# A change to a kernel

A Trainium2 kernel in raw Bass. Each change is traced through the code before it is run; then its result is given, and at the end why.

## The inputs

From the reference program:

~~~python
kernel_name = 'mk_recurrent_d1_jaxref_r8_f4af7a'
~~~

The reference program's inputs, by name, type and shape:

~~~text
L0_attn_x: float32 [4, 256, 512]
L0_attn_wq: float32 [512, 4096]
L0_attn_wk: float32 [512, 1024]
L0_attn_wv: float32 [512, 1024]
L0_attn_wo: float32 [4096, 512]
L0_ffn_w1: int32 [5504, 64]
L0_ffn_s1: float32 [11008]
L0_ffn_w2: int32 [5504, 64]
L0_ffn_s2: float32 [11008]
L0_ffn_w3: int32 [5504, 64]
L0_ffn_s3: float32 [11008]
~~~

## The kernel

This version passes the check below. Parts that the changes do not touch are left out, as marked.

~~~python
from contextlib import ExitStack
from functools import partial
import numpy as np
import concourse.bass as bass
from concourse import mybir
B, SEQ, D = 4, 256, 512
HD, NQ, NKV = 128, 32, 8
GH = NQ // NKV
HALF = HD // 2
F = 1376
GROUP = 64
P = 128
TOK = B * SEQ
NT = TOK // P
DT = D // P
IT = 512
FT = -(-F // P)
# ... lines 18 to 25 left out
RING = CHUNKS
VH = NKV * HD // 2
# ... lines 28 to 32 left out
def build(nc, x, wq, wk, wv, wo, w13, s13, w2, s2, const, shifts, out):
# ... lines 34 to 39 left out
    vals_v = nc.dram_tensor("vals", (TOK, NKV * HD), f32, kind="Internal").ap().rearrange("(t p) n -> p t n", p=P)
    ctx = ExitStack()
    with ctx:
        def sb(name, shape, dt, at=ctx):
            return at.enter_context(nc.sbuf_tensor(name, shape, dt))
        def sem(name):
            return ctx.enter_context(nc.semaphore(name))
        gate = sb("gate", [P, NT, D], f32)
# ... lines 48 to 51 left out
        raw = sb("raw", [P, RING, D], f32)
        wih = sb("wih", [P, 5, DT, P], f32r)
        wil = sb("wil", [P, 5, DT, P], f32r)
        xh = sb("xh", [P, DT, TOK], f32r)
        xl = sb("xl", [P, DT, TOK], f32r)
        main = ctx.enter_context(ExitStack())
        ffn = ctx.enter_context(ExitStack())
        W13h = sb("W13h", [P, 2, 2, DT, P], f32r, ffn)
        W13l = sb("W13l", [P, 2, 2, DT, P], f32r, ffn)
        pk = sb("pk", [P, 2, 2, PK], i32, ffn)
        sc = sb("sc", [P, 2, 2, PK], f32, ffn)
        nib = sb("nib", [P, 2, PK], i32, ffn)
        W13 = sb("W13", [P, 2, PK], f32, ffn)
        act_h = sb("act_h", [P, 2, IT], f32, ffn)
        pk2 = sb("pk2", [P, 2, D], i32, ffn)
        sc2 = sb("sc2", [P, 2, D], f32, ffn)
        nib2 = sb("nib2", [P, D], i32, ffn)
# ... lines 69 to 74 stand in the diff
        early = ffn.enter_context(ExitStack())
        xn = sb("xn", [P, NT, D], f32, early)
        wvh = sb("wvh", [P, 2, DT, VH], f32r, early)
        wvl = sb("wvl", [P, 2, DT, VH], f32r, early)
        stage = sb("stage", [P, 4, VH], f32, early)
        early.close()
        hh = sb("hh", [P, 4, TOK], f32r, ffn)
        hl = sb("hl", [P, 4, TOK], f32r, ffn)
        W2h = sb("W2h", [P, W2R, D], f32r, ffn)
        W2l = sb("W2l", [P, W2R, D], f32r, ffn)
        ffn.close()
# ... lines 86 to 89 left out
        q = sb("q", [P, GH, IT], f32, main)
        qh = sb("qh", [P, GH, 2, P], f32r, main)
        ql = sb("ql", [P, GH, 2, P], f32r, main)
        probs = sb("probs", [P, 2 * GH, 2 * P], f32, main)
# ... lines 94 to 96 left out
        pace = sb("pace", [P, 4 * GH], f32, main)
        nmx = sb("nmx", [P, 2 * GH, 2], f32, main)
        rsum = sb("rsum", [P, 2 * GH, 2], f32, main)
        rinv = sb("rinv", [P, 2 * GH, 2], f32, main)
        ph = sb("ph", [P, 3, GH * P], f32r, main)
        pl = sb("pl", [P, 3, GH * P], f32r, main)
        oh = sb("oh", [P, 4, GH, P], f32r, main)
        woh = sb("woh", [P, GH, D], f32r, main)
        ol = sb("ol", [P, 4, GH, P], f32r, main)
        wol = sb("wol", [P, GH, D], f32r, main)
        acc = sb("acc", [P, NT, D], f32, main)
        bank = [ctx.enter_context(nc.psum_tensor(f"bank{i}", [P, 512], f32)) for i in range(8)]
        S_B, PJ_B, T_B, O_B = bank[0:2], bank[2:4], bank[4:6], bank[6:8]
        X_B = (0, 1, 6, 7, 0, 1, 6, 7)
        F_B = (7, 6, 1, 0)
        const_in, id_in, shift_in, out_done = sem("const_in"), sem("id_in"), sem("shift_in"), sem("out_done")
        x_in = [sem(f"x_in{i}") for i in range(NT)]
        w13_in = [[sem(f"w13_in{i}{m}") for m in range(2)] for i in range(2)]
        w2_in = [sem(f"w2_in{i}") for i in range(2)]
        raw_in = [sem(f"raw_in{i}") for i in range(RING)]
        stats_done, mv_done, ln_small, std_done = (
            sem("stats_done"), sem("mv_done"), sem("ln_small"), sem("std_done"))
        wvh_done, wvl_first, wvl_done, vu_ps = sem("wvh_done"), sem("wvl_first"), sem("wvl_done"), sem("vu_ps")
        v_even, v_odd = sem("v_even"), sem("v_odd")
        v_kept = [sem(f"v_kept{i}") for i in range(4)]
        v_in = [sem(f"v_in{i}") for i in range(2)]
        xn_here, xn_done, xT_ps, xh_done, xl_done = sem("xn_here"), sem("xn_done"), sem("xT_ps"), sem("xh_done"), sem("xl_done")
        nib_done, W13_done, W13h_done, W13l_first, W13l_done = (
# ... lines 125 to 131 stand in the diff
        scores_ps, merged, masked, exp_done, rinv_done, probs_done = (
            sem("scores_ps"), sem("merged"), sem("masked"), sem("exp_done"), sem("rinv_done"), sem("probs_done"))
        proj_ps, cos_done, swapped, sin_done, rope_done = (
            sem("proj_ps"), sem("cos_done"), sem("swapped"), sem("sin_done"), sem("rope_done"))
        khq_done, klq_done = sem("khq_done"), sem("klq_done")
        vh_done, vl_done, kept = sem("vh_done"), sem("vl_done"), sem("kept")
        pT_ps, ph_done, pl_done = sem("pT_ps"), sem("ph_done"), sem("pl_done")
        o_ps, oh_done, ol_done = sem("o_ps"), sem("oh_done"), sem("ol_done")
        y_ps, acc_done = sem("y_ps"), sem("acc_done")
        wh_done, wl_done = sem("wh_done"), sem("wl_done")
        rest_mul, rest_done = sem("rest_mul"), sem("rest_done")
        final, last_final = sem("final"), sem("last_final")
        def wait(eng, s, value):
            if isinstance(value, int) and value <= 0:
                return
            eng.wait_ge(s, value)
# ... lines 148 to 153 stand in the diff
            return [i in tiles for tiles in PARTS].index(True)
        def turn(t, half):
            return 2 * t + half
        def unit(n):
# ... lines 158 to 163 stand in the diff
        def w2_slot(t):
            return W2R - 1 if t == FT - 1 else t % W2R
        def y_bank(g, bp, t):
            last = isinstance(g, int) and g == NKV - 1
            return t % 2 if last and (bp == 1 or t == 3) else (t + 1) % 2
# ... lines 169 to 178 left out
        def _(sp):
            def load_x(i):
                sp.dma_start(xn[:, i, :], x_v[:, i, :]).then_inc(x_in[i], 16)
            def load_wv(half, d):
                s = DT * half + d
                sp.dma_start(raw[:, s, :], wv[d * P:(d + 1) * P, half * VH:(half + 1) * VH]).then_inc(raw_in[s], 16)
            def load13(t, m):
                wait(sp, W13_done, 2 * t + m - 3)
                s = t % 2
                for half in range(2):
                    rows = slice(half * HALF, half * HALF + HALF)
                    sp.dma_start(pk[rows, s, m, :], w13[:, t, m, :]).then_inc(w13_in[s][m], 16)
                    sp.dma_start(sc[rows, s, m, :], s13[half, t, m:m + 1, :].to_broadcast([HALF, PK])) \
                        .then_inc(w13_in[s][m], 16)
            def load2(t):
                wait(sp, W2_done, t - 1)
                sp.dma_start(pk2[:, t % 2, :], w2[t]).then_inc(w2_in[t % 2], 16)
                sp.dma_start(sc2[:, t % 2, :], s2[t]).then_inc(w2_in[t % 2], 16)
            def keep_v(n):
                i, half = unit(n)
                if i % 2:
                    sp.wait_ge(v_odd, n // 2 + n % 2)
                else:
                    sp.wait_ge(v_even, n // 2 + 1)
                sp.dma_start(vals_v[:, i, half * VH:(half + 1) * VH], stage[:, n % 4, :]).then_inc(v_kept[n % 4], 16)
# ... lines 204 to 209 left out
            for d in range(DT):
                load_wv(1, d)
            for i in range(2, NT):
# ... lines 213 to 223 left out
            sp.dma_start(cst[:, 0:C_ID], const[:, 0:C_ID]).then_inc(const_in, 16)
            def load_in(slot, g, c):
                src = wk_v[:, :, bass.ds(g * HD, HD)] if c == 0 else \
                    wq_v[:, :, bass.ds(g * (GH * HD) + (c - 1) * HD, HD)]
                sp.dma_start(raw[:, slot, :].rearrange("p (t n) -> p t n", t=DT), src).then_inc(raw_in[slot], 16)
            def load_wo(slot, g, h):
                sp.dma_start(raw[:, slot, :], wo[bass.ds(g * (GH * HD) + h * HD, HD), :]).then_inc(raw_in[slot], 16)
            def load_v(g, bp):
# ... lines 232 to 239 stand in the diff
                load2(t - 2)
                if t == 3:
                    for c in range(5):
                        load_in(c, 0, c)
                    for h in range(GH):
# ... lines 245 to 247 left out
            sp.wait_ge(W2_done, FT)
            sp.wait_ge(hl_done, 2 * FT)
            for i in range(4):
                sp.wait_ge(v_kept[i], 16 * (VU // 4))
            for bp in range(2):
                load_v(0, bp)
            def group_loads(g, last):
                if not (isinstance(g, int) and g == 0):
                    for h in range(GH):
                        wait(sp, wl_done, wo_chunk(g, h) - RING + 1)
                        load_wo(5 + h, g, h)
                if not last:
                    load_v(g + 1, 0)
                    load_v(g + 1, 1)
                    for c in range(5):
                        wait(sp, wl_done, in_chunk(g + 1, c) - RING + 1)
                        load_in(c, g + 1, c)
            group_loads(0, False)
            with sp.Fori(1, NKV - 1) as g:
                group_loads(g, False)
            group_loads(NKV - 1, True)
            for t in range(NT):
                sp.wait_ge(wl_done, ALL_W + t - RING + 1)
                sp.dma_start(raw[:, t, :], x_v[:, t, :]).then_inc(raw_in[t], 16)
            for t in range(NT - 1):
                if t < NT - 2:
                    sp.wait_ge(final, t + 1)
                else:
                    sp.wait_ge(last_final, 1)
                sp.dma_start(out_v[:, t, :], gate[:, t, :]).then_inc(out_done, 16)
            for half in range(2):
                cols = slice(half * D // 2, (half + 1) * D // 2)
                sp.wait_ge(last_final, 2 + half)
                sp.dma_start(out_v[:, NT - 1, cols], gate[:, NT - 1, cols]).then_inc(out_done, 16)
            sp.wait_ge(out_done, 16 * (NT + 1))
        @block.gpsimd
        def _(pool):
# ... lines 285 to 289 left out
            def hid_lo(t, half):
                n = turn(t, half)
                pool.wait_ge(hh_done, n + 1)
                cols = slice(half * IT, half * IT + IT)
                nc.gpsimd.tensor_tensor(hl[:, t % 4, cols], act_h[:, n % 2, :], hh[:, t % 4, cols].bitcast(f32),
                                        ALU.subtract).then_inc(hl_done, 1)
            def w2_lo(t):
# ... lines 297 to 311 stand in the diff
            def w_lo(w, slot, hi, lo):
                pool.wait_ge(wh_done, w + 1)
                nc.gpsimd.tensor_tensor(lo, raw[:, slot, :], hi.bitcast(f32), ALU.subtract).then_inc(wl_done, 1)
            def flat(ap):
                return ap.rearrange("p t n -> p (t n)")
            def lo_in(g, c):
                w_lo(in_chunk(g, c), c, flat(wih[:, c]), flat(wil[:, c]))
            def lo_wo(g, h):
# ... lines 320 to 341 stand in the diff
            for h in range(3):
                lo_wo(0, h)
            sin_part(0, 0, 2)
            lo_wo(0, 3)
            sin_part(0, 0, 3)
            sin_part(0, 0, 4)
            sin_part(0, 1, 0)
            def near(g, bp, b):
                m = spread(keep.unsqueeze(1), P, GH, P)
                for p_, s_, out_ in ((ph, ph_done, ph), (pl, pl_done, pl)):
                    pool.wait_ge(s_, cnt(4, g, bp, 2 * b + 2))
                    wait(pool, o_ps, cnt(4, g, bp, 2 * b))
                    nc.gpsimd.tensor_tensor(out_[:, 2, :].rearrange("p (h n) -> p h n", h=GH),
                                            p_[:, 1, :].bitcast(f32).rearrange("p (h n) -> p h n", h=GH), m,
                                            ALU.mult).then_inc(kept, 1)
            def rest_product(t):
                pool.wait_ge(acc_done, 8 * (NKV - 2) + t + 1)
                pool.wait_ge(gate_done, NT)
                nc.gpsimd.tensor_tensor(acc[:, t, :], acc[:, t, :], gate[:, t, :], ALU.mult).then_inc(rest_mul, 1)
            def rest_sum(t):
                pool.wait_ge(rest_mul, t + 1)
                pool.wait_ge(raw_in[t], raw_use(t, NKV))
                nc.gpsimd.tensor_tensor(acc[:, t, :], acc[:, t, :], raw[:, t, :], ALU.add) \
                    .then_inc(rest_done, 1)
            def add_rest(t):
                pool.wait_ge(acc_done, 8 * (NKV - 1) + t + 1)
                nc.gpsimd.tensor_tensor(gate[:, t, :], gate[:, t, :], acc[:, t, :], ALU.add).then_inc(final, 1)
            def step(g, bp, last):
                ng, nbp = (g, 1) if bp == 0 else (g + 1, 0)
                w = bp == 0
                if last and bp == 1:
# ... lines 373 to 375 left out
                    for t in range(1, NT - 2):
                        add_rest(t)
                    return
                near(g, bp, 0)
                sin_part(ng, nbp, 0)
# ... lines 381 to 398 stand in the diff
                    for c in range(5):
                        lo_in(g + 1, c)
                elif isinstance(g, int) and g == NKV - 2:
                    for t in range(4):
                        rest_product(t)
                        rest_sum(t)
            def group(g, last=False):
                step(g, 0, last)
                step(g, 1, last)
            def first_step():
                near(0, 0, 0)
                sin_part(0, 1, 1)
                sin_part(0, 1, 2)
                sin_part(0, 1, 3)
                near(0, 0, 1)
                sin_part(0, 1, 4)
# ... lines 415 to 418 left out
            with pool.Fori(1, NKV - 2) as g:
                group(g)
            group(NKV - 2)
            group(NKV - 1, True)
        @block.scalar
        def _(act):
            def root(part):
                act.wait_ge(ln_small, 6 * part + 1)
                cols = slice(PARTS[part][0], PARTS[part][-1] + 1)
                nc.scalar.activation(std[:, 1, cols], std[:, 0, cols], ACT.Sqrt).then_inc(std_done, 1)
            def norm(i):
                act.wait_ge(ln_small, 6 * part_of(i) + 6)
# ... lines 431 to 443 left out
            def silu(t, half):
# ... lines 445 to 447 left out
                nc.scalar.activation(act_h[:, n % 2, :], bank[2 + 2 * (n % 2)][:, :], ACT.Silu).then_inc(silu_done, 1)
            def hid_hi(t, half):
                n = turn(t, half)
                act.wait_ge(h_done, n + 1)
                wait(act, ffn_ps, NT * (t // 2 - 1))
                nc.scalar.activation(hh[:, t % 4, half * IT:half * IT + IT], act_h[:, n % 2, :],
                                     ACT.Copy).then_inc(hh_done, 1)
            def w2_hi(t):
                act.wait_ge(W2_done, t + 1)
                wait(act, ffn_ps, NT * (t // 2 - W2R // 2 + 1))
                nc.scalar.activation(W2h[:, w2_slot(t), :], W2[:, t % 2, :], ACT.Copy).then_inc(W2h_done, 1)
            def wv_hi(half, d):
                s = DT * half + d
                act.wait_ge(raw_in[s], 16)
                nc.scalar.activation(wvh[:, half, d, :], raw[:, s, :], ACT.Copy).then_inc(wvh_done, 1)
            def v_out(pair, half):
# ... lines 464 to 467 left out
                nc.scalar.activation(stage[:, n % 4, :], bank[2 + n % 4][:, :], ACT.Copy).then_inc(v_even, 1)
            def w_hi(slot, n, hi):
                act.wait_ge(raw_in[slot], raw_use(slot, n))
                nc.scalar.activation(hi, raw[:, slot, :], ACT.Copy).then_inc(wh_done, 1)
# ... lines 472 to 476 left out
            act.wait_ge(warm_set, 1)
# ... lines 478 to 513 left out
            v_out(3, 1)
            for t in range(FT):
                silu(t, 0)
                hid_hi(t, 0)
# ... lines 518 to 527 stand in the diff
                    w13_hi(t + 2, 0)
                    w13_hi(t + 2, 1)
                if 4 <= t < 9:
                    hi_in(0, t - 4)
            def hi_wo(g, h):
                wait(act, y_ps, 8 * g)
                w_hi(5 + h, g, woh[:, h, :])
# ... lines 535 to 552 left out
            def exps(g, bp, b, h):
                s = 4 * b + h
                act.wait_ge(masked, cnt(8, g, bp, s + 1))
# ... lines 556 to 566 left out
            def p_hi(g, bp, b, r):
                act.wait_ge(pT_ps, cnt(4, g, bp, 2 * b + r + 1))
                wait(act, o_ps, cnt(4, g, bp, 2 * b))
                nc.scalar.activation(ph[:, r, :], T_B[r][:, :], ACT.Copy).then_inc(ph_done, 1)
            def o_hi(g, bp, j):
                act.wait_ge(o_ps, cnt(4, g, bp, j + 1))
                wait(act, y_ps, cnt(4, g, bp, j - 3))
                nc.scalar.activation(oh[:, j].rearrange("p h n -> p (h n)"), O_B[j % 2][:, :],
                                     ACT.Copy).then_inc(oh_done, 1)
            def gates(tiles):
                for t in tiles:
                    act.wait_ge(ffn_read, place(FT // 2, t))
                    nc.scalar.activation(gate[:, t, :], gate[:, t, :], ACT.Silu).then_inc(gate_done, 1)
# ... lines 580 to 584 left out
            act.wait_ge(ffn_ps, 5 * NT)
# ... lines 586 to 631 left out
            def step(g, bp, last):
# ... lines 633 to 636 left out
                if not more:
# ... lines 638 to 645 left out
                    for r in range(2):
                        p_hi(g, bp, 1, r)
# ... lines 648 to 650 left out
                p_hi(g, bp, 0, 0)
                p_hi(g, bp, 0, 1)
# ... lines 653 to 664 left out
                kq_hi(ng, nbp, 0)
                halves(ng, nbp, 2)
                exps(g, bp, 1, 2)
                exps(g, bp, 1, 3)
# ... lines 669 to 676 stand in the diff
                o_hi(g, bp, 3)
                exps(ng, nbp, 0, 0)
                kq_hi(ng, nbp, 4)
                exps(ng, nbp, 0, 1)
                if last:
# ... lines 682 to 685 left out
                if last:
# ... lines 687 to 693 left out
            def group(g, last=False):
                step(g, 0, last)
                step(g, 1, last)
            first_step()
            step(0, 1, False)
            with act.Fori(1, NKV - 1) as g:
                group(g)
            group(NKV - 1, True)
        @block.vector
        def _(dve):
# ... lines 704 to 706 left out
            def scales(part, between=None):
                tiles = PARTS[part]
                first, last = tiles[0], tiles[-1] + 1
# ... lines 710 to 712 left out
                dve.wait_ge(mv_done, last)
                v, r0, r, t = [std[:, n, first:last] for n in (0, 1, 2, 3)]
                nc.vector.tensor_scalar(v, mv[:, first:last, 1], EPS, None, ALU.add).then_inc(ln_small, 1)
# ... lines 716 to 718 left out
                nc.vector.reciprocal(r, r0).then_inc(ln_small, 1)
                dve.wait_ge(ln_small, 6 * part + 2)
                nc.vector.tensor_tensor(t, r, r, ALU.mult).then_inc(ln_small, 1)
                dve.wait_ge(ln_small, 6 * part + 3)
                nc.vector.scalar_tensor_tensor(out=r0, in0=t, scalar=-0.5, in1=v, op0=ALU.mult,
                                               op1=ALU.mult).then_inc(ln_small, 1)
                dve.wait_ge(ln_small, 6 * part + 4)
                nc.vector.scalar_tensor_tensor(out=t, in0=r0, scalar=1.5, in1=r, op0=ALU.add,
                                               op1=ALU.mult).then_inc(ln_small, 1)
                dve.wait_ge(ln_small, 6 * part + 5)
                nc.vector.scalar_tensor_tensor(out=v, in0=mv[:, first:last, 0], scalar=-1.0, in1=t, op0=ALU.mult,
                                               op1=ALU.mult).then_inc(ln_small, 1)
            def norm_here(i):
                dve.wait_ge(ln_small, 6 * part_of(i) + 5)
                nc.vector.tensor_scalar(xn[:, i, :], xn[:, i, :], mv[:, i, 0:1], std[:, 3, i:i + 1],
                                        ALU.subtract, ALU.mult).then_inc(xn_here, 1)
            def x_lo(i):
                dve.wait_ge(xh_done, i + 1)
                cols = slice(i * P, (i + 1) * P)
                nc.vector.tensor_tensor(xl[:, :, cols], bank[X_B[i]][:, :].rearrange("p (t n) -> p t n", t=DT),
                                        xh[:, :, cols].bitcast(f32), ALU.subtract).then_inc(xl_done, 1)
# ... lines 740 to 745 left out
            def scale13(t, m):
# ... lines 747 to 749 left out
                nc.vector.tensor_tensor(W13[:, m, :], nib[:, m, :], sc[:, t % 2, m, :], ALU.mult).then_inc(W13_done, 1)
# ... lines 751 to 758 left out
            def hid(t, half):
# ... lines 760 to 762 left out
                nc.vector.tensor_tensor(act_h[:, n % 2, :], act_h[:, n % 2, :], bank[3 + 2 * (n % 2)][:, :],
                                        ALU.mult).then_inc(h_done, 1)
            def dequant2(t):
                s = t % 2
                dve.wait_ge(w2_in[s], 32 * (t // 2 + 1))
                wait(dve, W2_done, t)
                nc.vector.tensor_tensor(nib2[:, :].rearrange("p (e j) -> p e j", j=4),
                                        pk2[:, s, :].rearrange("p (e j) -> p e j", j=4),
                                        spread(shc[:, 0:4].unsqueeze(1), P, P, 4), ALU.logical_shift_left) \
                    .then_inc(nib2_done, 1)
                dve.wait_ge(nib2_done, 2 * t + 1)
                nc.vector.tensor_scalar(nib2[:, :], nib2[:, :], 28, None, ALU.arith_shift_right) \
                    .then_inc(nib2_done, 1)
                dve.wait_ge(nib2_done, 2 * t + 2)
                wait(dve, W2l_done, t - 1)
                nc.vector.tensor_tensor(W2[:, s, :], nib2[:, :], sc2[:, s, :], ALU.mult).then_inc(W2_done, 1)
            def ffn_add(u, tiles=range(NT)):
                for i in tiles:
                    dve.wait_ge(ffn_ps, place(u, i))
                    src = bank[F_B[i % 4]][:, :]
                    if u == 0:
                        nc.vector.tensor_copy(gate[:, i, :], src).then_inc(ffn_read, 1)
                    else:
                        dve.wait_ge(ffn_read, 8 * u + (i - 7))
                        nc.vector.tensor_tensor(gate[:, i, :], gate[:, i, :], src, ALU.add).then_inc(ffn_read, 1)
            def wv_lo(half, d):
                s = DT * half + d
                dve.wait_ge(wvh_done, s + 1)
                nc.vector.tensor_tensor(wvl[:, half, d, :], raw[:, s, :], wvh[:, half, d, :].bitcast(f32),
                                        ALU.subtract).then_inc(wvl_done, 1)
            def v_step(pair, half):
# ... lines 794 to 797 left out
                nc.vector.tensor_tensor(stage[:, n % 4, :], bank[2 + n % 4][:, :], stage[:, n % 4 - 1, :],
                                        ALU.subtract).then_inc(v_odd, 1)
            nc.vector.memset(warm[:, :], 1.0).then_inc(warm_set, 1)
            stats(0)
            scales(0)
            norm_here(0)
            stats(1)
            scales(1, lambda: x_lo(0))
# ... lines 806 to 813 stand in the diff
            norm_here(2)
            v_step(0, 0)
            stats(4)
# ... lines 817 to 839 left out
            v_step(3, 1)
            for t in range(FT):
                if t + 2 < FT:
                    dequant13(t + 2, 0)
# ... lines 844 to 853 stand in the diff
                    ffn_add((t - 3) // 2, range(2))
                if t + 2 < FT:
                    w13_lo(t + 2, 0)
                if second_product:
# ... lines 858 to 860 left out
                if second_product:
                    ffn_add((t - 3) // 2, range(4, NT))
            def cos_part(g, bp, c):
# ... lines 864 to 867 left out
                nc.vector.tensor_tensor(dst.rearrange("p (b n) -> p b n", b=2),
                                        PJ_B[(5 * bp + c) % 2][:, :].rearrange("p (b n) -> p b n", b=2),
                                        spread(cos.unsqueeze(1), P, 2, SEQ), ALU.mult).then_inc(cos_done, 1)
# ... lines 871 to 878 left out
            def masking(g, bp, b, h0, heads=2):
                wait(dve, pT_ps, cnt(4, g, bp, 2 * b - 2))
                for h in range(h0, h0 + heads):
# ... lines 882 to 885 left out
                    nc.vector.copy_predicated(both, far.bitcast(i32), S_B[s % 2][:, P:2 * P]).then_inc(merged, 1)
# ... lines 887 to 892 left out
                    m.then_inc(masked, 1)
# ... lines 894 to 897 left out
            def both(g, bp, b, h0):
# ... lines 899 to 904 left out
                nc.vector.tensor_tensor(v, v, spread(w, P, 4, P), ALU.mult).then_inc(probs_done, 2)
            def p_lo(g, bp, b, r):
                dve.wait_ge(ph_done, cnt(4, g, bp, 2 * b + r + 1))
                nc.vector.tensor_tensor(pl[:, r, :], T_B[r][:, :], ph[:, r, :].bitcast(f32),
                                        ALU.subtract).then_inc(pl_done, 1)
# ... lines 910 to 913 left out
            def o_lo(g, bp, j):
                dve.wait_ge(oh_done, cnt(4, g, bp, j + 1))
                nc.vector.tensor_tensor(ol[:, j].rearrange("p h n -> p (h n)"), O_B[j % 2][:, :],
                                        oh[:, j].rearrange("p h n -> p (h n)").bitcast(f32),
                                        ALU.subtract).then_inc(ol_done, 1)
            def accumulate(g, bp, t):
                dve.wait_ge(y_ps, cnt(4, g, bp, t + 1))
                wait(dve, acc_done, cnt(4, g, bp, t - 7))
                a, o = acc[:, 4 * bp + t, :], O_B[y_bank(g, bp, t)][:, :]
                if isinstance(g, int) and g == 0:
                    nc.vector.tensor_copy(a, o).then_inc(acc_done, 1)
                else:
                    nc.vector.tensor_tensor(a, a, o, ALU.add).then_inc(acc_done, 1)
            def finish(bp, t):
                n = 4 * bp + t
                dve.wait_ge(y_ps, cnt(4, NKV - 1, bp, t + 1))
                dve.wait_ge(rest_done, n + 1)
                nc.vector.tensor_tensor(gate[:, n, :], O_B[y_bank(NKV - 1, bp, t)][:, :], gate[:, n, :], ALU.mult).then_inc(acc_done, 1)
                if n == NT - 2:
                    dve.wait_ge(acc_done, 8 * (NKV - 1) + n + 1)
                    nc.vector.tensor_tensor(gate[:, n, :], gate[:, n, :], acc[:, n, :], ALU.add) \
# ... lines 935 to 943 stand in the diff
                    dve.wait_ge(acc_done, ALL_Y + half)
                    nc.vector.tensor_tensor(gate[:, n, cols], gate[:, n, cols], acc[:, n, cols], ALU.add) \
                        .then_inc(last_final, 1)
            ffn_add(FT // 2 - 1, range(4))
            dve.wait_ge(const_in, 16)
# ... lines 949 to 951 left out
            ffn_add(FT // 2 - 1, range(6, NT))
# ... lines 953 to 967 left out
            def first_step():
# ... lines 969 to 972 left out
                p_lo(0, 0, 0, 0)
# ... lines 974 to 1003 left out
            def step(g, bp, last):
                ng, nbp = (g, 1) if bp == 0 else (g + 1, 0)
                more = not (last and bp == 1)
                if not more:
# ... lines 1008 to 1014 left out
                    p_lo(g, bp, 1, 0)
                    p_lo(g, bp, 1, 1)
# ... lines 1017 to 1023 left out
                p_lo(g, bp, 0, 0)
                p_lo(g, bp, 0, 1)
# ... lines 1026 to 1036 left out
                cos_part(ng, nbp, 3)
                kq_lo(ng, nbp, 1)
                if last:
                    finish(0, 0)
# ... lines 1041 to 1048 stand in the diff
                o_lo(g, bp, 3)
                kq_lo(ng, nbp, 3)
                masking(ng, nbp, 0, 1, 1)
                kq_lo(ng, nbp, 4)
                if last:
# ... lines 1054 to 1070 left out
            def group(g, last=False):
                step(g, 0, last)
                step(g, 1, last)
            first_step()
            step(0, 1, False)
            with dve.Fori(1, NKV - 1) as g:
# ... lines 1077 to 1079 left out
        def _(pe):
            def three(out_, pairs, ahead=None):
                n = len(pairs)
                for i, (sh, sl, mh, ml) in enumerate(pairs):
                    if ahead and i in ahead:
                        ahead[i]()
                    nc.tensor.matmul(out_, sh, mh, start=(i == 0), stop=False)
                    nc.tensor.matmul(out_, sh, ml, start=False, stop=False)
                    m = nc.tensor.matmul(out_, sl, mh, start=False, stop=(i == n - 1))
                return m
            def x_turn(i):
                if i in HERE:
                    pe.wait_ge(xn_here, HERE.index(i) + 1)
                else:
                    pe.wait_ge(xn_done, THERE.index(i) + 1)
                wait(pe, xl_done, i - 3)
                for d in range(DT):
                    m = nc.tensor.transpose(bank[X_B[i]][:, d * P:(d + 1) * P], xn[:, i, d * P:(d + 1) * P], ident)
                m.then_inc(xT_ps, 1)
            def w13_mult(t, half, m, ahead=None):
# ... lines 1100 to 1108 left out
                cols = slice(half * IT, half * IT + IT)
                three(bank[2 + 2 * (n % 2) + m][:, :],
                      [(W13h[:, s, m, d, :], W13l[:, s, m, d, :], xh[:, d, cols], xl[:, d, cols])
                       for d in range(DT)], ahead).then_inc(ab_ps, 1)
            def v_unit(n, ahead=None):
                i, half = unit(n)
                if n >= 4:
                    pe.wait_ge(v_odd if n % 2 else v_even, 2 * (n // 4) + half - 1)
                out_, cols = bank[2 + n % 4][:, :], slice(i * P, (i + 1) * P)
                pe.wait_ge(xh_done, i + 1)
# ... lines 1119 to 1136 stand in the diff
                        w13_mult(t, half, m)
            def w2_mult(u, pair, tiles=range(NT)):
                pe.wait_ge(W2l_done, 2 * u + len(pair))
                pe.wait_ge(hl_done, 4 * u + 2 * len(pair))
                for i in tiles:
                    wait(pe, ffn_read, 8 * u + (i - 3))
                    cols = slice(i * P, (i + 1) * P)
# ... lines 1144 to 1151 stand in the diff
            v_unit(0, partial(turned, 1))
            v_unit(1)
            v_unit(2)
            v_unit(3, partial(turned, 2, 3))
# ... lines 1156 to 1168 left out
            def project(g, bp, c, ahead=None):
# ... lines 1170 to 1172 left out
                cols = slice(bp * IT, bp * IT + IT)
                three(PJ_B[(5 * bp + c) % 2][:, :],
                      [(wih[:, c, d, :], wil[:, c, d, :], xh[:, d, cols], xl[:, d, cols])
                       for d in range(DT)], ahead).then_inc(proj_ps, 1)
            def scores(g, bp, b, h):
                s = 4 * b + h
                if b == 0:
                    pe.wait_ge(rope_done, cnt(5, g, bp, h + 2))
                wait(pe, masked, cnt(8, g, bp, s - 1))
                c = b * SEQ
                nc.tensor.matmul(S_B[s % 2][:, 0:P], q[:, h, c:c + P], k[:, bp, c:c + P], start=True, stop=True)
                if b == 0:
                    pe.wait_ge(klq_done, cnt(5, g, bp, h + 2))
                three(S_B[s % 2][:, P:3 * P], [(qh[:, h, b, :], ql[:, h, b, :], kh[:, bp, c:c + SEQ],
                                                kl[:, bp, c:c + SEQ])]).then_inc(scores_ps, 1)
# ... lines 1188 to 1197 left out
            def attend(g, bp, b, late=False):
                pe.wait_ge(vl_done, cnt(1, g, bp, 1))
                for t in range(2):
                    j = 2 * b + t
                    if b == 0:
                        wait(pe, acc_done, cnt(4, g, bp, t - 1 if late else 0))
                    else:
                        pe.wait_ge(ol_done, cnt(4, g, bp, t + 1))
                        if late or t:
                            pe.wait_ge(acc_done, cnt(4, g, bp, t + 1 if late else 1))
                    pe.wait_ge(pl_done, cnt(4, g, bp, 2 * b + t + 1))
                    near_h, near_l, both_h, both_l = [v[:, bp, 2 * b, :] for v in (vh, vl)] + [p_[:, t, :] for p_ in (ph, pl)]
                    nc.tensor.matmul(O_B[j % 2][:, :], near_h, both_h, start=True, stop=False)
                    nc.tensor.matmul(O_B[j % 2][:, :], near_h, both_l, start=False, stop=False)
                    m = nc.tensor.matmul(O_B[j % 2][:, :], near_l, both_h, start=False, stop=(t == 0))
                    if t:
                        step_h, step_l = [v[:, bp, 2 * b + 1, :] for v in (vh, vl)]
                        pe.wait_ge(kept, cnt(4, g, bp, 2 * b + 1))
                        nc.tensor.matmul(O_B[j % 2][:, :], step_h, ph[:, 2, :], start=False, stop=False)
                        nc.tensor.matmul(O_B[j % 2][:, :], step_l, ph[:, 2, :], start=False, stop=False)
                        pe.wait_ge(kept, cnt(4, g, bp, 2 * b + 2))
                        m = nc.tensor.matmul(O_B[j % 2][:, :], step_h, pl[:, 2, :], start=False, stop=True)
                    m.then_inc(o_ps, 1)
            def out_project(g, bp, t, ahead=None):
                n = y_bank(g, bp, t)
                if n == t % 2:
                    pe.wait_ge(ol_done, cnt(4, g, bp, t + 1))
                else:
                    pe.wait_ge(ol_done, cnt(4, g, bp, min(t + 2, 4)))
                if t == 3:
                    pe.wait_ge(acc_done, cnt(4, g, bp, 3 if isinstance(g, int) and g == NKV - 1 and bp == 0 else 2))
                if t == 2:
                    pe.wait_ge(acc_done, cnt(4, g, bp, 1))
                if bp == 0 and t == 0:
# ... lines 1232 to 1237 stand in the diff
            w2_mult(FT // 2 - 1, (0, 1), range(4, NT))
            project(0, 0, 2)
            w2_mult(FT // 2, (0,), range(4))
# ... lines 1241 to 1248 stand in the diff
            scores(0, 0, 0, 3)
            w2_mult(FT // 2, (0,), (5,))
            def first_step():
                def turned():
                    p_turn(0, 0, 0, 0)
                    p_turn(0, 0, 0, 1)
                scores(0, 0, 1, 0)
                scores(0, 0, 1, 1)
                project(0, 1, 1, {3: turned})
                project(0, 1, 2)
                pe.wait_ge(ffn_read, 6 * NT)
                attend(0, 0, 0)
                scores(0, 0, 1, 2)
                scores(0, 0, 1, 3)
                project(0, 1, 3)
                out_project(0, 0, 0)
                project(0, 1, 4, {1: lambda: p_turn(0, 0, 1, 0), 2: lambda: p_turn(0, 0, 1, 1)})
                scores(0, 1, 0, 0)
                attend(0, 0, 1)
                scores(0, 1, 0, 1)
                out_project(0, 0, 1)
                scores(0, 1, 0, 2)
                scores(0, 1, 0, 3)
                out_project(0, 0, 2)
                out_project(0, 0, 3)
            def step(g, bp, last):
# ... lines 1275 to 1277 left out
                if last and bp == 1:
                    out_project(g, 0, 3)
                    attend(g, bp, 0, True)
                    p_turn(g, bp, 1, 0)
                    p_turn(g, bp, 1, 1)
                    out_project(g, bp, 0)
# ... lines 1284 to 1290 stand in the diff
                scores(g, bp, 1, 1)
                project(ng, nbp, 1)
                attend(g, bp, 0)
                project(ng, nbp, 2)
                scores(g, bp, 1, 2)
                scores(g, bp, 1, 3)
                project(ng, nbp, 3)
                out_project(g, bp, 0)
                project(ng, nbp, 4, {1: lambda: p_turn(g, bp, 1, 0), 2: lambda: p_turn(g, bp, 1, 1)})
                scores(ng, nbp, 0, 0)
                attend(g, bp, 1)
                scores(ng, nbp, 0, 1)
                out_project(g, bp, 1)
                scores(ng, nbp, 0, 2)
                scores(ng, nbp, 0, 3)
                if last:
                    def first_two():
                        scores(ng, nbp, 1, 0)
                        scores(ng, nbp, 1, 1)
                    out_project(g, bp, 2, {2: first_two})
                    scores(ng, nbp, 1, 2)
                    scores(ng, nbp, 1, 3)
                    return
                out_project(g, bp, 2)
                out_project(g, bp, 3)
            def group(g, last=False):
                step(g, 0, last)
                step(g, 1, last)
# ... lines 1319 to 1353 left out
    half = np.concatenate([np.where(np.arange(P)[:, None] < HALF, 24, 28), np.full((P, 1), 28)], axis=1)
# ... lines 1355 to 1375 left out
~~~

## The check

Each version is built for the chip and then run in the instruction-level simulator with its race detector on. The run must end, and the outputs must be finite and agree with the reference within bounds. A version can fail by a data race, a semaphore race, a deadlock, NaN or inf, wrong values, a read of memory that it has not written, or a refusal by the build. The simulator fills memory that was never written with NaN and refuses most reads of bytes that still belong to an earlier tile.

## Change 1, to the kernel above

~~~diff
--- before.py
+++ after.py
@@ -69,6 +69,7 @@
         W2 = sb("W2", [P, 2, D], f32, ffn)
         shc = sb("shc", [P, 6], i32, ffn)
         warm = sb("warm", [P, 4], f32, ffn)
+        idle = sb("idle", [P, P], f32, ffn)
         stat = sb("stat", [P, NT, 6], f32, ffn)
         mv = sb("mv", [P, NT, 2], f32, ffn)
         std = sb("std", [P, 4, NT], f32, ffn)
@@ -125,7 +126,7 @@
             sem("nib_done"), sem("W13_done"), sem("W13h_done"), sem("W13l_first"), sem("W13l_done"))
         nib2_done, W2_done, W2h_done, W2l_done = (
             sem("nib2_done"), sem("W2_done"), sem("W2h_done"), sem("W2l_done"))
-        warm_set = sem("warm_set")
+        warm_set, idle_set = sem("warm_set"), sem("idle_set")
         ab_ps, silu_done, h_done, hh_done, hl_done = (
             sem("ab_ps"), sem("silu_done"), sem("h_done"), sem("hh_done"), sem("hl_done"))
         ffn_ps, ffn_read, gate_done = sem("ffn_ps"), sem("ffn_read"), sem("gate_done")
@@ -148,6 +149,8 @@
         def cnt(per, g, bp, c):
             return 2 * per * g + (per * bp + c)
         PARTS = ((0,), (1,), (2, 3), (4, 5, 6, 7))
+        FIRST_LOW = ((0, 0), (0, 1), (0, 2), (1, 0), (1, 1))
+        THEN_LOW = ((0, 3), (1, 2), (1, 3))
         HERE = (0, 1, 2, 4, 6)
         THERE = (3, 5, 7)
         def part_of(i):
@@ -158,6 +161,7 @@
             return 2 * (n // 4) + n % 2, n // 2 % 2
         def raw_use(slot, n):
             return 16 * (n + (2 if slot < 2 * DT else 1))
+        W2_AT = [()] + [(t - 1,) for t in range(1, FT - 2)] + [(FT - 3, FT - 2), (FT - 1,)]
         W2_ORDER = [range(NT)] * (FT // 2) + [(0, 1, 2, 3, 7, 6, 4, 5)]
         def place(u, i):
             return 8 * u + W2_ORDER[u].index(i) + 1
@@ -232,8 +236,8 @@
                 wait(sp, vl_done, cnt(1, g, bp, -1))
                 sp.dma_start(vraw[:, bp, :, :], vals_v[:, bp * (IT // P):(bp + 1) * (IT // P), bass.ds(g * HD, HD)]) \
                     .then_inc(v_in[bp], 16)
-            sp.wait_ge(wvl_first, 3)
-            sp.wait_ge(wvl_done, 5)
+            sp.wait_ge(wvl_first, 5)
+            sp.wait_ge(wvl_done, 3)
             for t in range(3, FT):
                 for m in range(2):
                     load13(t, m)
@@ -297,15 +301,19 @@
                 pool.wait_ge(W2h_done, t + 1)
                 nc.gpsimd.tensor_tensor(W2l[:, w2_slot(t), :], W2[:, t % 2, :], W2h[:, w2_slot(t), :].bitcast(f32),
                                         ALU.subtract).then_inc(W2l_done, 1)
-            def wv_lo(d):
-                pool.wait_ge(wvh_done, d + 1)
-                nc.gpsimd.tensor_tensor(wvl[:, 0, d, :], raw[:, d, :], wvh[:, 0, d, :].bitcast(f32),
+            def wv_lo(half, d):
+                s = DT * half + d
+                pool.wait_ge(wvh_done, s + 1)
+                nc.gpsimd.tensor_tensor(wvl[:, half, d, :], raw[:, s, :], wvh[:, half, d, :].bitcast(f32),
                                         ALU.subtract).then_inc(wvl_first, 1)
-            pool.wait_ge(xn_here, 1)
-            wv_lo(0)
-            pool.wait_ge(xn_here, 2)
-            wv_lo(1)
-            wv_lo(2)
+            nc.gpsimd.memset(idle[:, :], 0.0).then_inc(idle_set, 1)
+            pool.wait_ge(ln_small, 6)
+            wv_lo(0, 0)
+            wv_lo(0, 1)
+            pool.wait_ge(ln_small, 12)
+            wv_lo(0, 2)
+            wv_lo(1, 0)
+            wv_lo(1, 1)
             for t in range(2):
                 for m in range(2):
                     w13_first(t, m)
@@ -320,22 +328,25 @@
                 w_lo(wo_chunk(g, h), 5 + h, woh[:, h, :], wol[:, h, :])
             for t in range(FT):
                 hid_lo(t, 0)
-                if t > 0:
-                    w2_lo(t - 1)
-                if t == FT - 1:
-                    w2_lo(t)
+                for u in W2_AT[t]:
+                    w2_lo(u)
                 hid_lo(t, 1)
                 if 4 <= t < 9:
                     lo_in(0, t - 4)
-            def sin_part(g, bp, c):
+            def sin_product(g, bp, c):
                 s = (5 * bp + c) % 2
                 pool.wait_ge(swapped, cnt(5, g, bp, c + 1))
                 v = swap[:, s, :].rearrange("p (b n) -> p b n", b=2)
                 nc.gpsimd.tensor_tensor(v, v, spread(sin.unsqueeze(1), P, 2, SEQ), ALU.mult).then_inc(sin_done, 1)
+            def sin_sum(g, bp, c):
+                s = (5 * bp + c) % 2
                 pool.wait_ge(sin_done, cnt(5, g, bp, c + 1))
                 pool.wait_ge(cos_done, cnt(5, g, bp, c + 1))
                 dst = q[:, c - 1, :] if c else k[:, bp, :]
                 nc.gpsimd.tensor_tensor(dst, dst, swap[:, s, :], ALU.add).then_inc(rope_done, 1)
+            def sin_part(g, bp, c):
+                sin_product(g, bp, c)
+                sin_sum(g, bp, c)
             pool.wait_ge(const_in, 16)
             sin_part(0, 0, 0)
             sin_part(0, 0, 1)
@@ -381,18 +392,15 @@
                 if w:
                     for h in range(GH):
                         lo_wo(g, h)
-                if last:
-                    rest_product(4)
                 sin_part(ng, nbp, 1)
-                if last:
-                    rest_product(5)
                 sin_part(ng, nbp, 2)
-                sin_part(ng, nbp, 3)
+                sin_product(ng, nbp, 3)
                 near(g, bp, 1)
+                sin_sum(ng, nbp, 3)
                 sin_part(ng, nbp, 4)
                 if last:
-                    rest_product(6)
-                    rest_product(7)
+                    for t in range(4, NT):
+                        rest_product(t)
                     for t in range(4, NT):
                         rest_sum(t)
                 elif w:
@@ -518,10 +526,8 @@
                 if t == 1:
                     for i in range(4):
                         act.wait_ge(v_kept[i], 16 * (VU // 4))
-                if t > 0:
-                    w2_hi(t - 1)
-                if t == FT - 1:
-                    w2_hi(t)
+                for u in W2_AT[t]:
+                    w2_hi(u)
                 silu(t, 1)
                 hid_hi(t, 1)
                 if t + 2 < FT:
@@ -669,8 +675,8 @@
                 halves(ng, nbp, 3)
                 kq_hi(ng, nbp, 1)
                 p_hi(g, bp, 1, 0)
+                p_hi(g, bp, 1, 1)
                 kq_hi(ng, nbp, 2)
-                p_hi(g, bp, 1, 1)
                 halves(ng, nbp, 4)
                 kq_hi(ng, nbp, 3)
                 o_hi(g, bp, 2)
@@ -806,8 +812,8 @@
             norm_here(1)
             wv_lo(0, 3)
             x_lo(1)
-            for d in range(DT):
-                wv_lo(1, d)
+            wv_lo(1, 2)
+            wv_lo(1, 3)
             stats(2)
             stats(3)
             scales(2)
@@ -844,10 +850,8 @@
                 hid(t, 0)
                 if t + 2 < FT:
                     dequant13(t + 2, 1)
-                if t > 0:
-                    dequant2(t - 1)
-                if t == FT - 1:
-                    dequant2(t)
+                for u in W2_AT[t]:
+                    dequant2(u)
                 hid(t, 1)
                 second_product = t > 2 and t % 2
                 if second_product:
@@ -935,9 +939,9 @@
                         .then_inc(last_final, 1)
             def finish_last():
                 n = NT - 1
-                dve.wait_ge(y_ps, cnt(4, NKV - 1, 1, 4))
                 dve.wait_ge(rest_done, NT)
                 for half in range(2):
+                    dve.wait_ge(y_ps, cnt(4, NKV - 1, 1, 4 + half))
                     cols = slice(half * D // 2, (half + 1) * D // 2)
                     nc.vector.tensor_tensor(gate[:, n, cols], O_B[1][:, cols], gate[:, n, cols], ALU.mult) \
                         .then_inc(acc_done, 1)
@@ -1041,8 +1045,8 @@
                 else:
                     accumulate(g, bp, 0)
                 p_lo(g, bp, 1, 0)
+                p_lo(g, bp, 1, 1)
                 kq_lo(ng, nbp, 2)
-                p_lo(g, bp, 1, 1)
                 masking(ng, nbp, 0, 0, 1)
                 cos_part(ng, nbp, 4)
                 o_lo(g, bp, 2)
@@ -1119,18 +1123,24 @@
                 for d in range(DT):
                     pe.wait_ge(wvh_done, DT * half + d + 1)
                     nc.tensor.matmul(out_, xh[:, d, cols], wvh[:, half, d, :], start=(d == 0), stop=False)
-                if ahead:
+                if ahead and n:
                     ahead()
                 pe.wait_ge(xl_done, i + 1)
                 for d in range(DT):
                     nc.tensor.matmul(out_, xl[:, d, cols], wvh[:, half, d, :], start=False, stop=False)
-                for d in range(DT):
-                    if half == 0 and d < 3:
-                        pe.wait_ge(wvl_first, d + 1)
+                if ahead and not n:
+                    ahead()
+                for d in ((0, 1, 3, 2) if half == 0 else range(DT)):
+                    if (half, d) in FIRST_LOW:
+                        pe.wait_ge(wvl_first, FIRST_LOW.index((half, d)) + 1)
                     else:
-                        pe.wait_ge(wvl_done, d + 2 if half else 1)
-                    m = nc.tensor.matmul(out_, xh[:, d, cols], wvl[:, half, d, :], start=False, stop=(d == DT - 1))
+                        pe.wait_ge(wvl_done, THEN_LOW.index((half, d)) + 1)
+                    m = nc.tensor.matmul(out_, xh[:, d, cols], wvl[:, half, d, :], start=False,
+                                         stop=(d == (3 if half else 2)))
                 m.then_inc(vu_ps, 1)
+            def keep_busy(n):
+                for _ in range(n):
+                    nc.tensor.matmul(bank[5][:, 0:P], idle[:, :], idle[:, :], start=True, stop=True)
             def w13_tile(t):
                 for half in range(2):
                     for m in range(2):
@@ -1144,8 +1154,11 @@
                     three(bank[F_B[i % 4]][:, :],
                           [(hh[:, (2 * u + e) % 4, cols], hl[:, (2 * u + e) % 4, cols], W2h[:, w2_slot(2 * u + e), :],
                             W2l[:, w2_slot(2 * u + e), :]) for e in pair]).then_inc(ffn_ps, 1)
+            pe.wait_ge(idle_set, 1)
+            keep_busy(13)
             pe.wait_ge(id_in, 16)
             x_turn(0)
+            keep_busy(2)
             def turned(*tiles):
                 for i in tiles:
                     x_turn(i)
@@ -1232,6 +1245,13 @@
                     pe.wait_ge(wl_done, wo_chunk(g, GH - 1) + 1)
                 three(O_B[n][:, :], [(oh[:, t, h, :], ol[:, t, h, :], woh[:, h, :], wol[:, h, :])
                                      for h in range(GH)], ahead).then_inc(y_ps, 1)
+            def last_project():
+                pe.wait_ge(ol_done, cnt(4, NKV - 1, 1, 4))
+                pe.wait_ge(acc_done, cnt(4, NKV - 1, 1, 2))
+                for half in range(2):
+                    cols = slice(half * D // 2, (half + 1) * D // 2)
+                    three(O_B[1][:, cols], [(oh[:, 3, h, :], ol[:, 3, h, :], woh[:, h, cols], wol[:, h, cols])
+                                            for h in range(GH)]).then_inc(y_ps, 1)
             pe.wait_ge(h_done, 2 * FT - 1)
             project(0, 0, 0)
             project(0, 0, 1)
@@ -1241,8 +1261,9 @@
             project(0, 0, 3)
             project(0, 0, 4)
             w2_mult(FT // 2, (0,), (7, 6, 4))
+            pe.wait_ge(ffn_read, place(FT // 2, 7))
+            scores(0, 0, 0, 0)
             pe.wait_ge(ffn_read, place(FT // 2, 6))
-            scores(0, 0, 0, 0)
             scores(0, 0, 0, 1)
             project(0, 1, 0)
             scores(0, 0, 0, 2)
@@ -1284,7 +1305,7 @@
                     out_project(g, bp, 1)
                     attend(g, bp, 1, True)
                     out_project(g, bp, 2)
-                    out_project(g, bp, 3)
+                    last_project()
                     return
                 project(ng, nbp, 0)
                 scores(g, bp, 1, 0)
~~~

### Trace

1. Hunks in order.
- New SBUF tile `idle` [128,128] f32, new semaphore `idle_set`.
- New tables `FIRST_LOW`, `THEN_LOW`, `W2_AT`.
- SP: waits become `wvl_first>=5`, `wvl_done>=3`.
- Pool: `wv_lo(half,d)` five times, gated on `ln_small`; memset of `idle`; `w2_lo` follows `W2_AT`; `sin_part` split into `sin_product` and `sin_sum`; `rest_product(4..7)` moved after `sin_part(..,4)`.
- ACT: `w2_hi` follows `W2_AT`; `p_hi(g,bp,1,1)` moves before `kq_hi(..,2)`.
- DVE: only `wv_lo(0,3)`, `(1,2)`, `(1,3)`; `dequant2` follows `W2_AT`; `finish_last` waits on `y_ps` per half; `p_lo(g,bp,1,1)` moves earlier.
- PE: `v_unit` order and waits; `keep_busy` on `bank[5]`; `last_project` on `O_B[1]`; `scores(0,0,0,0)` behind `ffn_read>=place(5,7)`.

2. `wvl` counts. Pool increments `wvl_first` in the order (0,0),(0,1),(0,2),(1,0),(1,1), which is `FIRST_LOW`. DVE increments `wvl_done` for (0,3),(1,2),(1,3), which is `THEN_LOW`. The totals 5 and 3 match SP's waits before `raw` is reloaded. For half 0 the PE runs d=0,1,3,2 with waits first>=1, first>=2, done>=1, first>=3, and stops on d=2, the last. For half 1 the waits are first>=4, first>=5, done>=2, done>=3, with the stop on d=3. Each `wv_lo` waits `wvh_done>=s+1`.

3. Cycle through `ln_small>=12`? `scales(1, lambda: x_lo(0))` brings `ln_small` to 12. It needs `xh_done>=1`, hence `x_turn(0)`, which precedes `v_unit(0)` on the PE. In `v_unit(0)` the `ahead` call `x_turn(1)` now comes after `xl_done>=1` and needs `xn_here>=2` from `norm_here(1)`. None of these DVE steps waits on `wvl_first` or `vu_ps`. The placement of ACT's `root(1)` and `wv_hi` is left out; the printed lines form no cycle.

4. `idle` and `keep_busy`. The memset increments `idle_set`, and `pe.wait_ge(idle_set, 1)` precedes the first read. The operands are f32 SBUF and the output is 128 columns of `bank[5]`, one bank. No other engine touches `bank[5]` before `v_unit(3)` (bank 2+3%4=5) writes it with `start=(d == 0)`. The Trainium skill, "PSUM — Partial Sum Buffer", states that matmuls start and complete in program order, so the earlier writes land first. Growth is 512 bytes per partition. The later aliasing of those bytes by `main` tiles happens after many PE increments.

5. `W2_AT`. FT = ceil(1376/128) = 11. The list is (), then (t−1) for t=1..8, then (8,9) at t=9 and (10,) at t=10. Every u from 0 to 10 appears once and in order, so the counts hold. `dequant2(9)` waits `W2_done>=9`, `w2_in[1]>=160` and `W2l_done>=8`, which is `w2_lo(7)` at t=8. `load2(9)` is issued at SP t=11−... : the loop issues `load2(t - 2)` for t=3..10, that is u=1..8, and the loads of 9 and 10 sit in left-out lines after it. SP's last `load13(10,1)` needs `W13_done>=18`, produced by `dequant13(8,1)` at DVE t=6. `load2(9)` needs `W2_done>=8`, from DVE t=8. Neither depends on DVE t=9.

6. `w2_hi(9)` at ACT t=9 waits `ffn_ps>=8*(4 − W2R//2 + 1)`. W2R is left out. `w2_hi(8)` has the same bound, since 8//2 = 9//2 = 4, and it already ran at t=9, so the earlier `w2_hi(9)` adds no new dependency on `ffn_ps`. `w2_hi(10)` stays at t=10. It is no longer directly behind `w2_hi(9)`, and its own waits are unchanged. `w2_lo(9)` waits `W2h_done>=10` before `hid_lo(9,1)`. `hid(9,1)` follows `dequant2(9)`, and ACT has `w2_hi(9)` before `silu(9,1)`: the three engines keep one consistent order.

7. Pool reorder. `near(g,bp,1)` now precedes `sin_sum(ng,nbp,3)`. It needs `ph_done` and `pl_done` at cnt(4,g,bp,4). `p_hi(g,bp,1,1)` and `p_lo(g,bp,1,1)` were moved ahead of `kq_hi(..,2)` and `kq_lo(..,2)`, so they depend only on rope 1 and on `p_turn` inside `project(ng,nbp,4)`. That projection reuses PJ bank (5bp+4)%2, last used by c=2, which needs `cos_part(2)` and `halves(2)`, not `sin_sum(3)`. Before the change `near(..,1)` already needed `p_hi(1,1)`. No cycle arises, and `sin_sum` keeps its `sin_done` and `cos_done` waits. The `rest_product` order 4..7 is kept, so the `rest_mul` counts hold.

8. `scores(0,0,0,0)`. `W2_ORDER[5]` is (0,1,2,3,7,6,4,5), so place(5,7)=45 and place(5,6)=46. Tile 7 uses `F_B[3]`=bank 0 and tile 6 uses `F_B[2]`=bank 1. `scores` with s=0 writes `S_B[0]`=bank 0 after `ffn_read>=45`, and s=1 writes bank 1 after 46. The DVE's read order in the last round is left out; `place` encodes it, and each bank waits on its own reader.

9. `last_project` entry. It waits `ol_done>=cnt(4,7,1,4)`=64 and `acc_done>=62`, the same waits as `out_project(7,1,3)` with y_bank = 3%2 = 1. `O_B[1]` is bank 7. Half 0 covers columns 0:256 and brings `y_ps` to 64. Half 1 covers columns 256:512 of the same bank and brings `y_ps` to 65.

10. Do values survive? Half 1's first matmul has `start=True`. It clears the written bits of bank 7 but not the data, and half 0's group has already ended, so the sums are intact.

11. Does the DVE read bank 7 while the PE writes it? `finish_last` half 0 waits `rest_done>=8`, long since met, and `y_ps>=cnt(4,7,1,4)`=64. It then reads `O_B[1][:, 0:256]` on all 128 partitions. The PE goes straight from half 0 to half 1 with no wait: 12 matmuls into `O_B[1][:, 256:512]`. Nothing holds those writes for the DVE read, whose `acc_done` increment the PE never awaits. Nothing holds the read for `y_ps>=65`. The Trainium skill, "PSUM — Partial Sum Buffer", states that two engines on one bank × quadrant collide even at disjoint columns, and that PSUM must be guarded by bank, not by address. This is an unordered PE write against a DVE read of bank 7. Before the change the single wait covered the whole 512-column group.

12. Half 1's read waits `y_ps>=65` and is ordered. The counts are reachable, so no hang follows.

13. Weighing. Steps 2 to 8 close on printed lines, with ACT's prologue order and W2R unseen. Step 11 is a structural gap present on every schedule: the DVE read of bank 7's first half is unordered against the PE's writes to its second half. Forecast: a PSUM bank conflict, reported as a data race at the end of the kernel. The remaining chance of passing is that the detector judges by bytes rather than by bank.

Verdict before the run: it fails with a data race (chance of passing: 22 in 100).

### Result

The version failed with a data race.

~~~text
PsumBankConflict: PSUM bank conflict (core 0): DVE READ(bank7) and the earlier PE WRITE(bank7) both use PSUM bank 7, partitions 0-31, and nothing orders them: the earlier instruction is PE instruction #3827 and engine DVE is only synchronized with PE instructions through #3815.
Prior Instruction I-6322 :  PE Matmult out=[dt.float32@bank7_set+256:[[512, 128], [1, 256]]] in=[dt.float32r@woh_set+1792:[[2048, 128], [1, 256]], dt.float32r@ol_set+1920:[[2048, 128], [1, 128]]] start_tensor_calc=False stop_tensor_calc=True tile_size=(128, 128) tile_position=(0, 0)  update:S[y_ps]++1
Current Instruction I-3453 : DVE TensorTensor wait:S[y_ps]>=64 out=[dt.float32@gate_set+3584:[[4096, 128], [1, 256]]] in=[dt.float32@bank7_set:[[512, 128], [1, 256]], dt.float32@gate_set+3584:[[4096, 128], [1, 256]]] op=AluOpType.mult  update:S[acc_done]++1
~~~

## Trying a fix

Step 11: the DVE read behind y_ps>=64 is synchronized through PE #3815; writer #3827 is half 1's twelfth matmul, bank 7, columns 256 on. Half 1 gets its own bank: PJ_B[0] is idle after the last projection and, unlike a DVE wait for y_ps>=65, keeps half 0's early read.

~~~diff
--- before.py
+++ after.py
@@ -944,5 +944,5 @@
                     dve.wait_ge(y_ps, cnt(4, NKV - 1, 1, 4 + half))
                     cols = slice(half * D // 2, (half + 1) * D // 2)
-                    nc.vector.tensor_tensor(gate[:, n, cols], O_B[1][:, cols], gate[:, n, cols], ALU.mult) \
+                    nc.vector.tensor_tensor(gate[:, n, cols], (O_B[1], PJ_B[0])[half][:, cols], gate[:, n, cols], ALU.mult) \
                         .then_inc(acc_done, 1)
                     dve.wait_ge(acc_done, ALL_Y + half)
@@ -1251,5 +1251,5 @@
                 for half in range(2):
                     cols = slice(half * D // 2, (half + 1) * D // 2)
-                    three(O_B[1][:, cols], [(oh[:, 3, h, :], ol[:, 3, h, :], woh[:, h, cols], wol[:, h, cols])
+                    three((O_B[1], PJ_B[0])[half][:, cols], [(oh[:, 3, h, :], ol[:, 3, h, :], woh[:, h, cols], wol[:, h, cols])
                                             for h in range(GH)]).then_inc(y_ps, 1)
             pe.wait_ge(h_done, 2 * FT - 1)
~~~

Half 0 stays in bank 7 and half 1 goes to bank 2, so the early read and the later writes share no bank. The new risk is an older reader of bank 2. scores(7, 1, 0, 3) waits for rope_done of c=4, which follows cos_done and swapped; the latter likely covers the left-out ACT reads. No count or space total changes. y_ps still ends at 65, so a pass is likely. Chance of passing: 93 in 100.

The patched version passed the check.

The run confirms that no conflict is left between half 0's read and half 1's writes; the patched version was not run on a chip. The patch cures the fault, adds no wait, and keeps both the split group and the early read. The forecast's order against older readers of bank 2 rests partly on left-out lines, as its "likely" says; the run reported no conflict there.

## Why change 1 failed

The deciding rule is in the Trainium skill, "PSUM — Partial Sum Buffer": two engines that access one bank × quadrant at the same time collide even at disjoint columns. The kernel before the change waited once, `dve.wait_ge(y_ps, cnt(4, NKV - 1, 1, 4))`, for a single 512-column group. A chip would be harmed: that page reports `PSUM_COLLISION` and wrong read data when the accesses overlap (not run).

The trace in hindsight. Step 11 decided it, with the right pair and the count of 12 matmuls. The result settles step 13's doubt: the detector judges by bank.

Step 5 is garbled at "`load2(9)` is issued at SP t=11−...": the loop `range(3, FT)` covers only u=1..8, so no trip issues it, and its place is left out. Step 7 is false at "depend only on rope 1 and on `p_turn`": `p_hi` also has `wait(act, o_ps, cnt(4, g, bp, 2 * b))`, which for b=1 needs `attend(g, bp, 0)`. Steps 3, 6 and 8 rested partly on left-out lines (ACT's prologue, W2R, the DVE's last `ffn_add` order). The run of the patched version passed, so nothing behind those lines failed in the simulator.

To carry over. When a matmul group is split so that a reader can start on the first part, map each part to its PSUM bank. If the reader's wait covers only the first part while the PE writes the next part into the same bank and quadrants, the accesses can collide even at disjoint columns.
